# A change to a kernel

A Trainium2 kernel in raw Bass. Each change is traced through the code before it is run; then its result is given, and at the end why.

## The inputs

From the reference program:

~~~python
kernel_name = 'mk_metaformer_d4_conv_nchw256_r4_406051'
~~~

The reference program's inputs, by name, type and shape:

~~~text
x: float32 [8, 64, 16, 16]
L0_conv_Wq: float32 [64, 64]
L0_conv_bq: float32 [64]
L0_conv_Wk: float32 [64, 64]
L0_conv_bk: float32 [64]
L0_conv_Wv: float32 [128, 64]
L0_conv_bv: float32 [128]
L0_conv_Wf: float32 [64, 64]
L0_conv_bf: float32 [64]
L0_conv_bn_gamma: float32 [64]
L0_conv_bn_beta: float32 [64]
L0_conv_bn_mean: float32 [64]
L0_conv_bn_var: float32 [64]
L0_ffn_router_w: float32 [8, 64]
L0_ffn_w1: float32 [8, 64, 64]
L0_ffn_b1: float32 [8, 64]
L0_ffn_w2: float32 [8, 64, 64]
L0_ffn_b2: float32 [8, 64]
L1_conv_qkv_w: float32 [192, 64]
L1_conv_qkv_b: float32 [192]
L1_conv_fc_w: float32 [4, 4]
L1_conv_fc_b: float32 [4]
L1_conv_ln_g: float32 [16]
L1_conv_ln_b: float32 [16]
L1_conv_proj_w: float32 [64, 64]
L1_conv_proj_b: float32 [64]
L1_ffn_gate_w: float32 [64, 16]
L1_ffn_gate_b: float32 [16]
L1_ffn_w1: float32 [16, 64, 128]
L1_ffn_w2: float32 [16, 64, 128]
L1_ffn_w3: float32 [16, 128, 64]
L2_conv_phi_w: float32 [24, 256]
L2_conv_phi_b: float32 [24]
L2_conv_rms_w: float32 [256]
L2_conv_alpha_pre: float32 [1]
L2_conv_alpha_post: float32 [1]
L2_conv_alpha_res: float32 [1]
L2_conv_conv_w: float32 [64, 64, 3, 3]
L2_conv_conv_b: float32 [64]
L2_ffn_router_w: float32 [8, 64]
L2_ffn_w1: float32 [8, 64, 64]
L2_ffn_b1: float32 [8, 64]
L2_ffn_w2: float32 [8, 64, 64]
L2_ffn_b2: float32 [8, 64]
L3_conv_codebook: float32 [256, 64]
L3_ffn_gate_w: float32 [64, 8]
L3_ffn_gate_b: float32 [8]
L3_ffn_W1: float32 [8, 64, 128]
L3_ffn_b1: float32 [8, 128]
L3_ffn_W2: float32 [8, 128, 64]
L3_ffn_b2: float32 [8, 64]
~~~

## The kernel

This version passes the check below. Parts that the changes do not touch are left out, as marked.

~~~python
import concourse.bass as bass
from concourse import mybir
from contextlib import ExitStack
B, C, H, W = 8, 64, 16, 16
P = 128
NT = B * H * W // P
HALF = NT // 2
NPIX = H * W
DILS = (1, 2, 4, 8)
PADX = 8
CODES = 256
EPS_C, EPS_T = 1e-6, 1e-5
MOE = [dict(E=8, D2=64, act="gelu", skip=True, norm=True, swiglu=False),
       dict(E=16, D2=128, act="silu", skip=False, norm=True, swiglu=True),
       dict(E=8, D2=64, act="gelu", skip=True, norm=True, swiglu=False),
# ... lines 16 to 22 stand in the diff
    "r": [("rw0", P, 8), ("rw1", P, 16), ("rw2", P, 8), ("rw3", P, 8), ("gb1", P, 16), ("gb3", P, 8),
          ("b1_0", P, 4), ("b1_2", P, 4), ("b1_3", P, 8), ("b2_0", 16, 64), ("b2_2", 16, 64), ("b2_3", 16, 64),
          ("rank8", P, 8), ("rank16", P, 16)],
    "l1": [("qkvw", P, 192), ("qkvb", P, 192), ("shift", P, 8 * P), ("fcrep", P, 4), ("fcb", P, 64), ("fcmask", P, 64),
           ("lng", P, 1), ("lnb", P, P), ("projw", P, 64), ("projb", P, 64)],
    "l2": [("samebatch", P, P), ("phi", 64, 96), ("rms", 64, 4), ("phib", P, 24), ("alpha", P, 24),
           ("convw", P, 576), ("convb", P, 64), ("cbT", P, CODES), ("first64", P, 1)],
    "w2": [("w2_0", P, 256), ("w2_2", P, 256)],
    "m0": [("w1_0", P, 512)],
    "m1": [("w1_1", P, 2048), ("wu_1", P, 2048), ("w2_1", P, 1024)],
    "m2": [("w1_2", P, 512)],
    "m3": [("w1_3", P, 1024), ("w2_3", P, 512)],
}
STAGED = ("m0", "m1", "m2", "m3")
WSCALE = 64.0
# ... lines 38 to 51 stand in the diff
def pack_columns(spec):
    at, where = 0, {}
    for name, rows, cols in spec:
        where[name] = (at, rows, cols)
        at += cols
    return where, at
def metaformer(nc: bass.Bass, dram, codebook, out):
    fp32, fp16, i32, u32 = mybir.dt.float32, mybir.dt.float16, mybir.dt.int32, mybir.dt.uint32
    ALU = mybir.AluOpType
    ACT = mybir.ActivationFunctionType
    AX = mybir.AxisListType.X
    ctx = ExitStack()
    with ctx:
        def sb(name, shape, dt=fp32):
            return ctx.enter_context(nc.sbuf_tensor(name, shape, dt))
        def sem(name):
            return ctx.enter_context(nc.semaphore(name))
        packs, K = {}, {}
        kvx_mem = sb("kvx_mem", [P, 3 * (NT + 2 * PADX) * 2 * C])
# ... lines 71 to 76 stand in the diff
            else:
                packs[pk] = sb("pack_" + pk, [P, width])[:, :]
            for name, (at, rows, cols) in where.items():
                K[name] = packs[pk][0:rows, at:at + cols]
        where, width = pack_columns(HALF_PACK)
        packs["half"] = sb("pack_half", [P, width], fp16)[:, :]
        for name, (at, rows, cols) in where.items():
            K[name] = packs["half"][0:rows, at:at + cols]
        at, _, cols = where["sel0"]
        K["sel0_rows"] = packs["half"][0:P, at:at + cols]
        WH, WL = {}, {}
        for _, name in SPLIT + [("", "mix"), ("", "projs")]:
# ... lines 89 to 91 left out
        res = sb("res", [P, NT, C])
        base = sb("base", [P, NT, C])
        xn = sb("xn", [P, NT, C])
        xt = sb("xt", [P, NT, 2, C], fp16)
        xs = sb("xs", [P, NT * P], fp16)
# ... lines 97 to 99 left out
        veps = sb("veps", [P, 64])
        rstd = sb("rstd", [P, 64])
        seed = sb("seed", [P, 64], i32)
        step_part = sb("step_part", [P, 64])
# ... lines 104 to 109 stand in the diff
        kvs = sb("kvs", [P, 64])
        gsum = sb("gsum", [P, 4])
        lg_mem = sb("lg_mem", [P, NT * 72])
        bdc = lg_mem[:, 0:512].rearrange("p (j b c) -> p j b c", j=4, b=16)
        bdg = lg_mem[:, 512:1024].rearrange("p (j b c) -> p j b c", j=4, b=16)
        eg = big[:, 2048:3072].rearrange("p (j n) -> p j n", j=4)
        qkg = big[:, 3072:4096].rearrange("p (j n) -> p j n", j=4)
# ... lines 117 to 120 left out
        q1 = sb("q1", [P, NT, C])
        kvx = kvx_mem[:, :].rearrange("p (r x a c) -> p r x a c", r=3, a=2, c=C)
# ... lines 123 to 126 left out
        lm = sb("lm", [P, P])
        ls = sb("ls", [P, P])
        stk = q1
        mix = sb("mix", [64 * 2, 64])
# ... lines 131 to 136 stand in the diff
        zrow = sb("zrow", [1, 512], fp16)
        xsum = sb("xsum", [P, 64])
        pooled = sb("pooled", [P, 64])
        pooledT = sb("pooledT", [64, P])
# ... lines 141 to 147 left out
        cb2 = big[:, 1024:1024 + CODES]
# ... lines 149 to 154 left out
        zq = kvx_mem[:, NT * CODES:NT * (CODES + C)].rearrange("p (t c) -> p t c", c=C)
# ... lines 156 to 162 left out
        cT = sb("cT", [P, NT * P], fp16)
# ... lines 164 to 171 left out
        acc_out = big[:, 0:512].rearrange("p (a n) -> p a n", a=2)
        b2low = sb("b2low", [16, 65])
        b2both = sb("b2both", [16, 64], fp16)
        bank = [ctx.enter_context(nc.psum_tensor(f"bank{i}", [P, 512], fp32)) for i in range(8)]
# ... lines 176 to 182 stand in the diff
            "logit_product logit_summed value_product tap_row_summed kv1_out kv1_in shift_out shift_in att_sub att_exp mix_set mix_out pb_out pbias_in "
            "cent_ready fsq_ready proj_out "
            "pads_set stack_T stack_act xsum_ready pool_out phis_ready poolT_in co_out cz_ready "
# ... lines 186 to 192 stand in the diff
        def spreads(m):
            return chunks * sum(units[a] for a in SPREAD if a < m)
        def added_before(m):
            return chunks * sum(units[a] for a in DIRECT if a < m)
        def low_on_pool(m, k):
            return MOE[m]["swiglu"] or k % 2 == 1
        def lows(m, k, pool):
# ... lines 200 to 205 stand in the diff
        slots = [big[:, 768 * n:768 * n + 768] for n in range(6)] + \
                [pool_prod[:, 768 * n:768 * n + 768] for n in range(3)]
        logit_slots = [slots[4 + n % 4] for n in range(4)] + slots[0:4] + [slots[4 + n % 4] for n in range(4)]
        def taps(r, i, a, c0, c1):
            first = kvx[:, r, PADX - DILS[i]:PADX - DILS[i] + NT, a, c0:c1]
            (part, parts), (tile, tiles), (one, cols) = first.ap
            return bass.AP(first.tensor, first.offset,
# ... lines 213 to 219 stand in the diff
                t = slice(4 * c, 4 * c + 4)
                sp.dma_start(out[:, t, :], res[:, t, :]).then_inc(S["stored"], 16)
            sp.wait_ge(S["stored"], 16 * chunks)
        @block.gpsimd
        def _(pool):
            def scale_weights(names):
                for name in names:
                    pool.wait_ge(loaded[PACK_OF[name]], 16)
                    if name not in POOL_SCALED:
                        pool.wait_ge(S["weight_high"], HIGHS.index(name) + 1)
                    nc.gpsimd.tensor_scalar(K[name], K[name], WSCALE, 1.0, ALU.mult, ALU.mult)\
                        .then_inc(S["weight_scaled"], 1)
            def weight_lows(names):
                for name in names:
                    pool.wait_ge(S["weight_high"], HIGHS.index(name) + 1)
                    cols = K[name].shape[1]
                    pool.wait_ge(S["weight_scaled"], POOL_LOWS.index(name) + 1)
                    for at in range(0, cols, SPLIT_COLS):
                        part = slice(at, min(at + SPLIT_COLS, cols))
                        last = nc.gpsimd.tensor_tensor(WL[name][:, part], K[name][:, part], WH[name][:, part],
                                                       ALU.subtract)
                    last.then_inc(S["weight_low_pool"], 1)
            nc.gpsimd.memset(zrow[:, :], 0.0).then_inc(S["consts_set"], 1)
            nc.gpsimd.memset(probe[:, :], 0.0).then_inc(S["consts_set"], 1)
# ... lines 244 to 251 stand in the diff
                for k in range(chunks * units[m]):
                    if low_on_pool(m, k):
                        n = first_unit[m] + k
# ... lines 255 to 266 left out
            scale_weights(["convw", "cbT"])
            weight_lows(["convw", "cbT"])
# ... lines 269 to 275 left out
            nc.gpsimd.tensor_tensor(base[:, :, :], res[:, :, :],
                                    cbs[:, :].unsqueeze(1).broadcast_to([P, NT, C]), ALU.add)\
# ... lines 278 to 280 left out
            nc.gpsimd.tensor_tensor(base[:, :, :], base[:, :, :], fx[:, :, :], ALU.add).then_inc(S["conv_added"], 1)
# ... lines 282 to 289 left out
        def _(act):
            for pk in ("c0", "half", "c1", "m0", "l1", "m2", "w2"):
                act.dma_start(packs[pk], dram[pk]).then_inc(loaded[pk], 16)
            def high(name, c, src=xn):
                act.wait_ge(S["src_ready"], chunks * SPL.index(name) + c + 1)
                nc.scalar.activation(xt[:, 4 * c:4 * c + 4, 0, :], src[:, 4 * c:4 * c + 4, :], ACT.Copy)\
                    .then_inc(S["high_ready"], 1)
            def split(name, between=None):
                src = {"stk": stk, "fln": fx}.get(name, xn)
                for c in range(2 if name in AFTER_MOE else 0, chunks):
                    high(name, c, src)
                if between:
                    between()
                if name in TRN:
                    act.wait_ge(S["halves_T"], 2 * TRN.index(name) + 1)
                    nc.scalar.activation(xs[:, 0:1024], bank[6][:, :].bitcast(fp16), ACT.Copy)\
                        .then_inc(S["chan_act"], 1)
# ... lines 307 to 313 left out
            def load_table(function):
                act.wait_ge(S["consts_set"], 2)
                nc.scalar.activation(probe[:, 1:2], probe[:, 0:1], function)
            def moe(m):
                cfg = MOE[m]
                E = cfg["E"]
# ... lines 320 to 328 left out
                N = chunks * units[m]
                if m == 3:
                    for k in range(N):
# ... lines 332 to 335 left out
                        for dst, done in ((g, "act_out"), (gh, "unit_high")):
                            nc.scalar.activation(dst[:, n % DEPTH, :], bank[k % 4][:, :], ACT.Gelu,
                                                 bias=K["b1_3"][:, k % units[m]:k % units[m] + 1],
                                                 scale=1 / WSCALE).then_inc(S[done], 1)
                    return
                if m in SPREAD:
                    for k in range(N):
# ... lines 343 to 346 left out
                        nc.scalar.activation(g[:, n % DEPTH, :], bank[k % 4][:, :], ACT.Gelu,
                                             bias=K[f"b1_{m}"][:, k % units[m]:k % units[m] + 1],
                                             scale=1 / WSCALE).then_inc(S["act_out"], 1)
# ... lines 350 to 352 left out
                    high(f"ln{2 * m + 2}", 0)
                    high(f"ln{2 * m + 2}", 1)
                    return
                for k in range(N + LAG + 1):
                    n = first_unit[m] + k
                    if k == N - 5:
                        high(f"ln{2 * m + 2}", 0)
                    if k == N - 3:
                        high(f"ln{2 * m + 2}", 1)
                    if k < N:
# ... lines 363 to 365 left out
                        nc.scalar.activation(g[:, n % DEPTH, :], bank[k % 2][:, :], ACT.Silu, scale=1 / WSCALE)\
                            .then_inc(S["act_out"], 1)
                    if HIGH_LAG <= k < N + HIGH_LAG:
                        n -= HIGH_LAG
                        act.wait_ge(S["weighted"], n + 1)
                        nc.scalar.activation(gh[:, n % DEPTH, :], gw[:, n % DEPTH, :], ACT.Copy)\
                            .then_inc(S["unit_high"], 1)
            def weight_high(name):
                if name in POOL_SCALED:
                    act.wait_ge(S["weight_scaled"], POOL_SCALED.index(name) + 1)
                else:
                    act.wait_ge(loaded[PACK_OF[name]], 16)
                nc.scalar.activation(WH[name], K[name], ACT.Copy, scale=1.0 if name in POOL_SCALED else WSCALE)\
# ... lines 379 to 395 stand in the diff
                nc.scalar.activation(qC[:, 4 * j:4 * j + 4, :], bank[6 + j][:, :], ACT.Copy)\
                    .then_inc(S["q_chan"], 1)
            act.wait_ge(S["gmax_ready"], 1)
# ... lines 399 to 402 left out
            split("ln1")
            act.wait_ge(loaded["r"], 16)
            act.wait_ge(S["weight_low_pool"], len(POOL_SCALED))
# ... lines 406 to 408 left out
            split("ln2")
            for n, (i, r) in enumerate(SHIFTS):
                act.wait_ge(S["shift_out"], n + 1)
                for kv in range(2):
                    nc.scalar.activation(kvx[:, r, PADX:PADX + NT, kv, 16 * i:16 * i + 16],
                                         bank[4 + n % 4][:, :].rearrange("p (x a c) -> p x a c", a=2, c=16)[:, :, kv, :],
                                         ACT.Copy).then_inc(S["shift_in"], 1)
# ... lines 416 to 419 left out
            split("stk")
            for h in range(2):
                act.wait_ge(S["cent_ready"], h + 1)
                nc.scalar.activation(fq[:, 8 * h:8 * h + 8, :], fx[:, 8 * h:8 * h + 8, :], ACT.Square)\
                    .then_inc(S["fsq_ready"], 1)
            split("fln")
            split("ln3")
            moe(1)
            load_table(ACT.Exp)
            split("ln4")
            for x in range(NT):
# ... lines 431 to 435 left out
                nc.scalar.activation(stack[:, :, x, :], bank[2 + x % 4][:, 0:3 * P].rearrange("p (r t) -> p r t", r=3),
                                     ACT.Copy).then_inc(S["stack_act"], 1)
            act.wait_ge(S["post_ready"], 1)
            for h in range(2):
                act.wait_ge(S["conv_out"], h + 1)
                nc.scalar.activation(fx[:, 8 * h:8 * h + 8, :], bank[h][:, :].rearrange("p (x c) -> p x c", c=C),
                                     ACT.Copy, scale=sc[:, 5:6]).then_inc(S["conv_scaled"], 1)
# ... lines 443 to 459 left out
        def _(dve):
# ... lines 461 to 468 left out
            def row(ap, n):
                return ap.unsqueeze(1).broadcast_to([ap.shape[0], n] + list(ap.shape[1:]))
            def rsqrt(dst, src, n):
                bits = seed[:, 0:n]
                seq(V.tensor_scalar(bits, src.bitcast(i32), 1, None, ALU.arith_shift_right))
                seq(V.tensor_scalar(dst.bitcast(i32), bits, -1.0, float(0x5F1FFFF9), ALU.mult, ALU.add))
                tmp, part = bits.bitcast(fp32), step_part[:, 0:n]
                seq(V.scalar_tensor_tensor(tmp, dst, -0.703952253, dst, ALU.mult, ALU.mult))
                seq(V.tensor_tensor(tmp, tmp, src, ALU.mult))
                seq(V.scalar_tensor_tensor(dst, tmp, 1.68191391, dst, ALU.add, ALU.mult))
                V.scalar_tensor_tensor(tmp, dst, -1.0, dst, ALU.mult, ALU.mult)
                seq(V.tensor_scalar_mul(part, dst, 3.0 / 8))
                seq(V.tensor_tensor(tmp, tmp, src, ALU.mult))
                seq(V.scalar_tensor_tensor(tmp, tmp, 10.0 / 3, tmp, ALU.add, ALU.mult))
                seq(V.scalar_tensor_tensor(dst, tmp, 5.0, part, ALU.add, ALU.mult))
            def low(name, c, src=xn):
                t = slice(4 * c, 4 * c + 4)
                dve.wait_ge(S["high_ready"], chunks * SPL.index(name) + c + 1)
                V.tensor_tensor(xt[:, t, 1, :], src[:, t, :], xt[:, t, 0, :], ALU.subtract)\
                    .then_inc(S["low_ready"], 1)
            def split(name):
                src = {"stk": stk, "fln": fx}.get(name, xn)
                for c in range(2 if name in AFTER_MOE else 0, chunks):
                    low(name, c, src)
                if name in TRN:
                    dve.wait_ge(S["halves_T"], 2 * TRN.index(name) + 2)
                    V.tensor_copy(xs[:, 1024:2048], bank[7][:, :].bitcast(fp16)).then_inc(S["chan_vec"], 1)
            def stats(src, x0, x1, eps, signal=False):
                for x in range(x0, x1):
                    last = V.bn_stats(bst[:, x, :], src[:, x, :])
                    if x == x0 and signal:
                        last.then_inc(S["norm_begun"], 1)
                seq(last)
                st, t = bst[:, x0:x1, :], slice(x0, x1)
                V.tensor_tensor(mean[:, t], st[:, :, 1], st[:, :, 4], ALU.add)
                V.tensor_tensor(gap[:, t], st[:, :, 1], st[:, :, 4], ALU.subtract)
                seq(V.tensor_tensor(veps[:, t], st[:, :, 2], st[:, :, 5], ALU.add))
                V.tensor_scalar_mul(mean[:, t], mean[:, t], 0.5)
                V.scalar_tensor_tensor(gap[:, t], gap[:, t], 0.25, gap[:, t], ALU.mult, ALU.mult)
                seq(V.tensor_scalar(veps[:, t], veps[:, t], 1.0 / C, eps, ALU.mult, ALU.add))
                seq(V.tensor_tensor(veps[:, t], veps[:, t], gap[:, t], ALU.add))
# ... lines 510 to 514 left out
            def early_norm(step):
# ... lines 516 to 553 left out
                else:
                    x = slice(4 * (step - 22), 4 * (step - 22) + 4)
                    V.tensor_tensor(xn[:, x, :], xn[:, x, :], bc(rstd[:, x], C), ALU.mult).then_inc(S["src_ready"], 1)
# ... lines 557 to 564 left out
            def ln(s, src, eps):
                x0 = 8 if f"ln{s}" in AFTER_MOE else 0
                stats(src, x0, NT, eps, signal=True)
                rsqrt(rstd[:, x0:NT], veps[:, x0:NT], NT - x0)
                normed(src, x0, NT)
                dve.wait_ge(S["src_ready"], chunks * SPL.index(f"ln{s}") + chunks)
                if s == 6:
                    code_distance(0)
                split(f"ln{s}")
# ... lines 574 to 577 left out
            def routing(m):
                cfg = MOE[m]
                E = cfg["E"]
# ... lines 581 to 657 left out
                V.tensor_copy(cT[0:2 * E, 1024:2048], bank[5][0:2 * E, :].bitcast(fp16)).then_inc(S["comb_vec"], 1)
            def moe(m):
                cfg = MOE[m]
                routing(m)
                U = units[m]
                N = chunks * U
# ... lines 664 to 670 left out
            def turned_units(m):
                U, N = units[m], chunks * units[m]
# ... lines 673 to 722 left out
                dve.wait_ge(S["src_ready"], chunks * SPL.index(f"ln{2 * m + 2}") + 2)
# ... lines 724 to 727 left out
            def add_output(m, j):
                U = units[m]
# ... lines 730 to 738 left out
            def gated_units(m):
                U, N, n0 = units[m], chunks * units[m], first_unit[m]
                for k in range(N + LAG + 1):
                    if k < N:
                        dve.wait_ge(S["act_out"], n0 + k + 1)
# ... lines 744 to 756 left out
                    if k == LAG + 2 * U + 24:
                        dve.wait_ge(S["src_ready"], chunks * SPL.index(f"ln{2 * m + 2}") + 2)
                        low(f"ln{2 * m + 2}", 0)
                    if k == LAG + 2 * U + 26:
                        low(f"ln{2 * m + 2}", 1)
                dve.wait_ge(S["out_added"], added_before(m) + N)
            def plain_units(m):
                N, n0 = chunks * units[m], first_unit[m]
                for k in range(N + PLAIN_LAG):
                    if k < N and not low_on_pool(m, k):
                        n = n0 + k
# ... lines 768 to 772 left out
            def mix_weights():
                dve.wait_ge(loaded["l1"], 16)
                seq(V.tensor_tensor(mix[:, :].rearrange("p (t c) -> p t c", c=16),
                                    K["fcmask"].rearrange("p (t c) -> p t c", c=16), bc(K["fcrep"], 16), ALU.mult))
                for h in range(2):
                    q = slice(64 * h, 64 * h + 64)
                    last = V.tensor_tensor(mix[q, :], mix[q, :], K["ident"][q, 64 * h:64 * h + 64], ALU.add)
                seq(last)
            def projection_weights():
                seq(V.tensor_scalar_mul(projs[:, :], K["projw"], K["lng"]))
                for name, a in (("mix", mix[:, :]), ("projs", projs[:, :])):
                    seq(V.tensor_scalar_mul(WH[name], a, WSCALE))
                    V.scalar_tensor_tensor(WL[name], a, WSCALE, WH[name], ALU.mult, ALU.subtract)\
                        .then_inc(S["mix_set"], 1)
            def last_bias():
                V.tensor_scalar_mul(b2both[:, :], K["b2_3"], WSCALE)
                V.tensor_scalar_add(b2low[:, 64:65], K["headmask"][0:16, 0:1], -1.0)
                seq(V.tensor_scalar_mul(b2low[:, 0:64], K["b2_3"], WSCALE))
                V.scalar_tensor_tensor(b2both[:, :], b2both[:, :], b2low[:, 64:65], b2low[:, 0:64], ALU.mult, ALU.add)\
                    .then_inc(S["b2_both"], 1)
            def phi_sums():
                dve.wait_ge(loaded["l2"], 16)
                seq(V.tensor_tensor(phig[:, :, :], K["phi"].rearrange("p (k n) -> p k n", n=4), row(K["rms"], 24),
# ... lines 796 to 802 stand in the diff
                    V.scalar_tensor_tensor(WL[name], K[name], WSCALE, WH[name], ALU.mult, ALU.subtract)\
                        .then_inc(S["weight_low_vec"], 1)
# ... lines 805 to 818 stand in the diff
            qk = qkv[:, :, 0:P].rearrange("p t (a c) -> p t a c", a=2)
            rq = ms[:, :].rearrange("p (t a) -> p t a", a=2)
            for a, dst in ((1, qk[:, :, 1, :]), (0, q1[:, :, :])):
                for t in (slice(0, HALF), slice(HALF, NT)):
                    V.tensor_tensor(dst[:, t, :], qk[:, t, a, :], bc(rq[:, t, a], 64), ALU.mult)\
                        .then_inc(S["qk_normed"], 1)
            seq(V.tensor_scalar_add(small[:, :], K["bnv"], 1e-5))
            rsqrt(bns[:, :], small[:, :], 64)
# ... lines 827 to 832 left out
            dve.wait_ge(S["kv_out"], 1)
            seq(V.tensor_tensor(kvm[:, :, :], bank[4][:, :].rearrange("p (j c) -> p j c", c=P),
                                row(K["headmask"], 4), ALU.mult))
            seq(V.tensor_reduce(kvc[:, :, :], kvm[:, :, :].rearrange("p j (g c) -> p j c g", c=16), AX, ALU.add))
            flat = kvc[:, :, :].rearrange("p j c -> p (j c)")
            V.tensor_tensor(kvs[:, :], flat, flat, ALU.mult).then_inc(S["kv_sq"], 1)
            dve.wait_ge(S["kvn_out"], 1)
            seq(V.tensor_scalar_add(veps[:, :], bank[5][:, 0:64], 1e-8))
            rsqrt(kvs[:, :], veps[:, :], 64)
            seq(V.tensor_tensor(flat, flat, kvs[:, :], ALU.mult))
            seq(V.tensor_reduce(gsum[:, :], kvc[:, :, 8:16], AX, ALU.add))
            blocks = row(bc(K["blockmask"], 8), 4)
# ... lines 845 to 848 left out
            weight_lows(["w2_1", "rw0", "w1_0", "qkvw", "rw1", "rw2"])
            dve.wait_ge(S["gate_out"], 1)
            for j in range(2):
                last = V.tensor_reduce(small[:, 2 * j:2 * j + 2],
                                       bank[2 + j][:, :].rearrange("p (a c) -> p a c", c=NPIX), AX, ALU.max)
            seq(last)
            V.tensor_scalar_mul(small[:, 4:8], small[:, 0:4], -1.0 / 128).then_inc(S["gmax_ready"], 1)
            weight_lows(["w1_2", "rw3"])
# ... lines 857 to 865 left out
            dve.wait_ge(loaded["c1"], 16)
# ... lines 867 to 876 left out
            dve.wait_ge(loaded["r"], 16)
            dve.wait_ge(S["src_ready"], chunks * SPL.index("ln1") + chunks)
# ... lines 879 to 965 left out
            dve.wait_ge(S["src_ready"], chunks * SPL.index("stk") + chunks)
# ... lines 967 to 989 left out
            for c in range(chunks):
                q = slice(16 * c, 16 * c + 16)
                V.tensor_tensor(f3[:, q, :], f3[:, q, :], bc(rstd[:, q], 16), ALU.mult).then_inc(S["src_ready"], 1)
            dve.wait_ge(S["src_ready"], chunks * SPL.index("fln") + chunks)
# ... lines 994 to 1003 left out
            V.tensor_reduce(xsum[:, :], xn[:, :, :].rearrange("p x c -> p c x"), AX, ALU.add).then_inc(S["xsum_ready"], 1)
# ... lines 1005 to 1064 left out
            dve.wait_ge(S["src_ready"], chunks * SPL.index("ln7") + chunks)
# ... lines 1066 to 1068 left out
        def _(pe):
            T = nc.tensor
            ident = K["ident"]
            def transposed(name):
                for j in range(2):
                    if name in AFTER_MOE:
                        pe.wait_ge(S["acc_in"], chunks * SPREAD.index(AFTER_MOE.index(name)) + 3 + j)
                    for x in range(8):
                        if x % 4 == 0:
                            pe.wait_ge(S["low_ready"], chunks * SPL.index(name) + 2 * j + x // 4 + 1)
                        mm = T.transpose(bank[6 + j][:, :].bitcast(fp16)[:, P * x:P * x + P],
                                         xt[:, 8 * j + x, :, :].rearrange("p a c -> p (a c)"), K["identh"])
                    mm.then_inc(S["halves_T"], 1)
            def chan_ready(name):
                pe.wait_ge(S["chan_act"], TRN.index(name) + 1)
                pe.wait_ge(S["chan_vec"], TRN.index(name) + 1)
            def project(dst, x, name):
                T.matmul(dst, xs[:, P * x:P * x + P], WH[name], start=True, stop=False)
                return T.matmul(dst, xs[:, P * x:P * x + P], WL[name], start=False, stop=True)
            def keep_warm(n, unused=7):
                for _ in range(n):
                    T.matmul(bank[unused][:, :], xs[:, 0:P], xs[:, 0:512], start=True, stop=True)
            def warm_for_norm(s, n):
                pe.wait_ge(S["norm_begun"], s + 1)
                keep_warm(n, unused=2)
            def split_weights(name):
                if name in POOL_LOWS:
                    pe.wait_ge(S["weight_low_pool"], POOL_LOWS.index(name) + 1)
                else:
                    pe.wait_ge(S["weight_low_vec"], VEC_LOWS.index(name) + 1)
            def moe(m):
                cfg = MOE[m]
                E, U = cfg["E"], units[m]
                sel = K["sel3" if m == 3 else "sel0"]
                N = chunks * U
                n0 = first_unit[m]
                ahead = 0 if cfg["swiglu"] else 1
                early_units = 2 if cfg["swiglu"] else 4
                def first(k):
# ... lines 1108 to 1118 left out
                    for name, dst in names:
                        T.matmul(dst[:, :], WH[name][:, P * un:P * un + P], x, start=True, stop=False)
                        mm = T.matmul(dst[:, :], WL[name][:, P * un:P * un + P], x, start=False, stop=True)
                    mm.then_inc(S["h_out"], 1)
# ... lines 1123 to 1128 left out
                def second(k):
# ... lines 1130 to 1138 left out
                    for part, a in ((gh, 0), (gl, 1)):
# ... lines 1140 to 1142 left out
                        for t in range(4):
                            for b, w in ((0, WH), (1, WL)):
                                mm = T.matmul(out_bank[:, 64 * t:64 * t + 64],
# ... lines 1146 to 1150 left out
                    mm.then_inc(S["second_out"], 1)
                def tile_pairs(ap):
                    return ap.rearrange("p (u h k) -> p h u k", h=2, k=P)
                def turned_second(k):
# ... lines 1155 to 1165 left out
                    for h in range(2):
                        mm = T.matmul(acc[64 * h:64 * h + 64, 0:256], K[f"w2_{m}"][:, 64 * un:64 * un + 64],
                                      tile_pairs(gw[:, n % DEPTH, :])[:, h], start=False, stop=(un == U - 1),
                                      skip_group_check=True)
                    mm.then_inc(S["second_out"], 1)
                def turn_back(c):
                    done = SPREAD.index(m) * chunks + c
                    pe.wait_ge(S["acc_copied"], done + 1)
                    for u in range(2):
                        mm = T.transpose(bank[6 + c % 2][:, 256 + P * u:256 + P * u + P],
                                         acc_out[:, c % 2, P * u:P * u + P], ident)
                    mm.then_inc(S["acc_T"], 1)
# ... lines 1178 to 1180 left out
                else:
                    split_weights(f"w1_{m}")
                    pe.wait_ge(loaded["w2"], 16)
                for x in range(NT):
                    mm = project(bank[5][:, E * x:E * x + E], x, f"rw{m}")
                mm.then_inc(S["logits_out"], 1)
                for k in range(early_units):
                    first(k)
                keep_warm(12)
                if m in SPREAD:
                    for j in range(2):
                        pe.wait_ge(S["comb_ready"], 2 * SPREAD.index(m) + j + 1)
                        for x in range(8):
                            mm = T.transpose(bank[4 + j][0:2 * E, :].bitcast(fp16)[:, P * x:P * x + P],
                                             c2[:, 8 * j + x, 0:2 * E], K["identh"])
                        mm.then_inc(S["comb_T"], 1)
                    keep_warm(6)
# ... lines 1198 to 1208 left out
                if m in SPREAD:
                    pe.wait_ge(S["consts_set"], 5)
# ... lines 1211 to 1222 left out
                    turn_back(chunks - 1)
                    return
                for k in range(N + LAG):
                    if early_units <= k + ahead < N:
# ... lines 1227 to 1245 stand in the diff
                for e in range(2):
                    for h in range(2):
                        tt = 2 * (2 * j + e) + h
                        mm = T.matmul(bank[4][64 * h:64 * h + 64, P * j:P * j + P], qkv[:, tt, 64:128],
                                      qkv[:, tt, 128:256], start=(j == 0 and e == 0), stop=(j == 3 and e == 1),
                                      skip_group_check=True)
            mm.then_inc(S["kv_out"], 1)
            for i in range(HALF):
                if i % 4 == 0:
                    pe.wait_ge(S["qk_normed"], 3 + i // 4)
                if i == 4:
                    pe.wait_ge(S["kv_sq"], 1)
                    T.matmul(bank[5][:, 0:64], K["headmean"], kvs[:, :], start=True, stop=True)\
                        .then_inc(S["kvn_out"], 1)
                mm = T.transpose(bank[6 + i // 4][:, P * (i % 4):P * (i % 4) + P],
                                 q1[:, 2 * i:2 * i + 2, :], ident)
                if i % 4 == 3:
                    mm.then_inc(S["q_T"], 1)
            pe.wait_ge(S["q_chan"], 2)
            keep_warm(14, unused=7)
            for n, (bd, b0) in enumerate(((bdg, 2), (bdc, 0))):
                pe.wait_ge(S["heads_ready"], n + 1)
                for j in range(4):
                    mm = T.matmul(bank[b0 + j // 2][:, 256 * (j % 2):256 * (j % 2) + 256], bd[:, j, :, :].rearrange("p a c -> p (a c)"),
                                  qC[:, 2 * j:2 * j + 2, :], start=True, stop=True)
                mm.then_inc(S["gate_out"], 1)
            keep_warm(10, unused=7)
            pe.wait_ge(S["gated"], 4)
            pe.wait_ge(S["wf_in"], 1)
            for j in range(2):
                for x in range(8):
                    for h in range(2):
                        q = slice(64 * h, 64 * h + 64)
                        mm = T.matmul(bank[j][q, 64 * x:64 * x + 64],
                                      qkg[q, :, :].rearrange("p j (y x) -> p (j y) x", x=W)[:, :, 8 * j + x],
                                      wfs[q, :], start=True, stop=True, skip_group_check=True)
                mm.then_inc(S["wf_out"], 1)
            warm_for_norm(1, 20)
            transposed("ln1")
            moe(0)
            warm_for_norm(2, 14)
            transposed("ln2")
            pe.wait_ge(S["mix_set"], 2)
            T.matmul(bank[4][:, 0:64], K["lnb"][0:64, :], K["projw"][0:64, :], start=True, stop=True)\
                .then_inc(S["pb_out"], 1)
            chan_ready("ln2")
            split_weights("qkvw")
            for n in range(8):
                if n >= 4:
                    pe.wait_ge(S["kv1_in"], n - 3)
                for e in range(2):
                    mm = project(bank[n % 4][:, 192 * e:192 * e + 192], 2 * n + e, "qkvw")
                mm.then_inc(S["kv1_out"], 1)
            keep_warm(8, unused=5)
# ... lines 1300 to 1308 left out
            keep_warm(10, unused=3)
            pe.wait_ge(S["logit_product"], 4)
            products = big[:, 0:3072].rearrange("p (i g c) -> p i g c", i=4, c=8)
            for c in range(8):
                mm = T.matmul(bank[0][:, 0:384], ident, products[:, :, :, c], start=(c == 0), stop=(c == 7))
            mm.then_inc(S["logit_summed"], 1)
            for m in range(9):
                pe.wait_ge(S["value_product"], m + 1)
                for s in range(3):
                    mm = T.matmul(bank[2 + m // 3][:, 0:256], ident, slots[m % 6][:, 256 * s:256 * s + 256],
                                  start=(m % 3 == 0 and s == 0), stop=(m % 3 == 2 and s == 2))
                mm.then_inc(S["tap_row_summed"], 1)
            for name, weight, done in (("stk", "mix", "mix_out"), ("fln", "projs", "proj_out")):
                if name == "stk":
                    keep_warm(8, unused=5)
# ... lines 1324 to 1328 left out
                for x in range(NT):
                    mm = project(bank[x // 8][:, 64 * (x % 8):64 * (x % 8) + 64], x, weight)
                mm.then_inc(S[done], 1)
# ... lines 1332 to 1335 left out
            pe.wait_ge(S["low_ready"], chunks * SPL.index("ln4") + chunks)
# ... lines 1337 to 1359 left out
            for x in range(NT):
                pe.wait_ge(S["stack_act"], x + 1)
                for x0, x1 in ((max(x - 1, 0), min(x + 2, 8)), (max(x - 1, 8), min(x + 2, NT))):
                    if x0 >= x1:
                        continue
                    dst = bank[x0 // 8][:, 64 * (x0 % 8):64 * (x0 % 8) + 64 * (x1 - x0)]
                    for r in range(3):
                        for w in (WH, WL):
                            taps = w["convw"][:, 192 * r + 64 * (x0 - x + 1):192 * r + 64 * (x1 - x + 1)]
                            mm = T.matmul(dst, stack[:, r, x, :], taps, start=False, stop=(x == NT - 1),
                                          skip_group_check=True)
                if x in (8, NT - 1):
                    mm.then_inc(S["conv_out"], 1)
            warm_for_norm(5, 18)
            transposed("ln5")
            moe(2)
            warm_for_norm(6, 14)
            transposed("ln6")
            chan_ready("ln6")
            split_weights("cbT")
            pe.wait_ge(S["consts_set"], 3)
            for n in range(8):
                if n >= 4:
                    pe.wait_ge(S["nd_ready"], 2 * (n - 3))
                for x in (2 * n, 2 * n + 1):
# ... lines 1385 to 1387 left out
                    for w in (WH, WL):
                        mm = T.matmul(dst, xs[:, P * x:P * x + P], w["cbT"], start=False, stop=(w is WL))
                mm.then_inc(S["dot_out"], 1)
            warm_for_norm(7, 16)
            transposed("ln7")
            moe(3)
def kernel(**inputs):
    import numpy as np
    import concourse.bacc as bacc
    from concourse.bass_utils import run_bass_kernel_spmd
    v = {k: np.asarray(a) for k, a in inputs.items()}
    two = lambda a: np.concatenate([a, a], axis=0)
    every = lambda a: np.broadcast_to(a, (P,) + a.shape)
# ... lines 1401 to 1412 stand in the diff
    parts["rank8"] = every(np.arange(8, 0, -1, dtype=np.float32))
    parts["rank16"] = every(np.arange(16, 0, -1, dtype=np.float32))
    for m, s in ((0, "L0_ffn_"), (2, "L2_ffn_")):
        parts[f"rw{m}"] = two(v[s + "router_w"].T)
        parts[f"w1_{m}"] = two(v[s + "w1"].transpose(1, 0, 2).reshape(64, 512))
        parts[f"b1_{m}"] = v[s + "b1"].reshape(4, P).T
        parts[f"w2_{m}"] = v[s + "w2"].reshape(4, P, 64).transpose(1, 0, 2).reshape(P, 256)
        parts[f"b2_{m}"] = two(v[s + "b2"])
    parts["rw1"], parts["gb1"] = two(v["L1_ffn_gate_w"]), every(v["L1_ffn_gate_b"])
    parts["w1_1"] = two(v["L1_ffn_w1"].transpose(1, 0, 2).reshape(64, 2048))
    parts["wu_1"] = two(v["L1_ffn_w2"].transpose(1, 0, 2).reshape(64, 2048))
    parts["w2_1"] = v["L1_ffn_w3"].transpose(1, 0, 2).reshape(P, 1024)
    parts["rw3"], parts["gb3"] = two(v["L3_ffn_gate_w"]), every(v["L3_ffn_gate_b"])
    parts["w1_3"] = two(v["L3_ffn_W1"].transpose(1, 0, 2).reshape(64, 1024))
    parts["b1_3"] = v["L3_ffn_b1"].T
    parts["w2_3"] = v["L3_ffn_W2"].transpose(1, 0, 2).reshape(P, 512)
    parts["b2_3"] = two(v["L3_ffn_b2"])
    parts["qkvw"], parts["qkvb"] = two(v["L1_conv_qkv_w"].T), every(v["L1_conv_qkv_b"])
    b, y = np.arange(P) // H, np.arange(P) % H
    shift = [(b[:, None] == b[None, :]) & (y[:, None] == y[None, :] + r * d) for d in DILS for r in (-1, 1)]
    parts["shift"] = np.stack(shift, axis=1).astype(np.float32).reshape(P, 8 * P)
    parts["fcrep"] = two(np.repeat(v["L1_conv_fc_w"].T, 16, axis=0))
    parts["fcb"] = every(np.repeat(v["L1_conv_fc_b"], 16))
    ch = np.arange(64) % 16
    parts["fcmask"] = two((ch[:, None] == ch[None, :]).astype(np.float32))
    parts["lng"] = np.tile(v["L1_conv_ln_g"], 8)[:, None]
    parts["lnb"] = np.broadcast_to(np.tile(v["L1_conv_ln_b"], 8)[:, None], (P, P))
    parts["projw"], parts["projb"] = two(v["L1_conv_proj_w"].T), every(v["L1_conv_proj_b"])
    parts["samebatch"] = (b[:, None] == b[None, :]).astype(np.float32)
    parts["phi"] = v["L2_conv_phi_w"].reshape(24, 4, 64).transpose(2, 0, 1).reshape(64, 96)
    parts["rms"] = v["L2_conv_rms_w"].reshape(4, 64).T
    parts["phib"] = every(v["L2_conv_phi_b"])
    parts["alpha"] = every(np.concatenate([np.repeat(v["L2_conv_alpha_" + n], k)
                                           for n, k in (("pre", 4), ("post", 4), ("res", 16))]))
    parts["convw"] = two(v["L2_conv_conv_w"].transpose(1, 2, 3, 0)[:, :, ::-1, :].reshape(64, 576))
    parts["convb"] = every(v["L2_conv_conv_b"])
    parts["cbT"] = two(v["L3_conv_codebook"].T)
    parts["first64"] = (np.arange(P) < 64).astype(np.float32)[:, None]
# ... lines 1451 to 1456 left out
        parts[name] = (np.tile(np.arange(E), 2)[:, None] == expert[None, :]) * size
# ... lines 1458 to 1465 left out
    for pk, spec in PACKS.items():
# ... lines 1467 to 1477 left out
~~~

## The check

Each version is built for the chip and then run in the instruction-level simulator with its race detector on. The run must end, and the outputs must be finite and agree with the reference within bounds. A version can fail by a data race, a semaphore race, a deadlock, NaN or inf, wrong values, a read of memory that it has not written, or a refusal by the build. The simulator fills memory that was never written with NaN and refuses most reads of bytes that still belong to an earlier tile. The race detector takes semaphore waits and drains, with what follows from them, as order. Queue order serves between TensorE's matmuls and transposes, except in the row-tile case below; on another engine it does not order a compute instruction's write after an earlier compute instruction's read, whatever the distance. It also counts as data races, when nothing orders them, two engines on one PSUM bank and 32-partition quadrant, reads included; two matmuls from different row tiles of one tiling mode into one bank and quadrant; and two Pool instructions in which different Q7 cores both read or both write the same 16 partitions, the cores being counted from each operand's start partition. A wait on an engine's compute instruction covers its earlier compute instructions. Most reads of SBUF or PSUM bytes last written under another tensor's name are refused, padding included.

## Change 1, to the kernel above

~~~diff
--- before.py
+++ after.py
@@ -16,7 +16,8 @@
        dict(E=8, D2=128, act="gelu", skip=False, norm=False, swiglu=False)]
 PACKS = {
     "x": [("xT", P, NT * C)],
-    "c0": [("wqkv", P, 256), ("bqkv", P, 256), ("ident", P, P), ("headmask", P, 128),
+    "xc": [("xC", P, NT * C)],
+    "c0": [("wqkv", P, 256), ("center", P, P), ("bqkv", P, 256), ("ident", P, P), ("headmask", P, 128),
            ("headmean", P, P), ("blockmask", P, 16), ("wf", P, 64), ("bf", P, 64), ("bng", P, 64), ("bnb", P, 64),
            ("bnm", P, 64), ("bnv", P, 64)],
     "c1": [("xR", P, NT * C)],
@@ -38,14 +39,14 @@
 CSCALE = 16.0
 SPREAD = [0, 2]
 DIRECT = [1, 3]
-SPLIT = [("c0", "wqkv"), ("r", "rw0"), ("m0", "w1_0"), ("l1", "qkvw"), ("r", "rw1"), ("m1", "w1_1"),
+SPLIT = [("r", "rw0"), ("m0", "w1_0"), ("l1", "qkvw"), ("r", "rw1"), ("m1", "w1_1"),
          ("m1", "wu_1"), ("m1", "w2_1"), ("l2", "convw"), ("r", "rw2"), ("m2", "w1_2"), ("l2", "cbT"),
          ("r", "rw3"), ("m3", "w1_3"), ("m3", "w2_3")]
 SPLIT_COLS = 512
 PACK_OF = {name: pk for pk, name in SPLIT}
-HIGHS = ["wqkv", "w1_1", "wu_1", "w2_1", "rw0", "w1_0", "qkvw", "rw1", "rw2", "w1_2", "rw3", "w1_3", "w2_3",
+HIGHS = ["w1_1", "wu_1", "w2_1", "rw0", "w1_0", "qkvw", "rw1", "rw2", "w1_2", "rw3", "w1_3", "w2_3",
          "convw", "cbT"]
-POOL_SCALED = ["wqkv", "w1_1", "wu_1"]
+POOL_SCALED = ["w1_1", "wu_1"]
 POOL_LOWS = POOL_SCALED + ["convw", "cbT"]
 VEC_LOWS = [name for name in HIGHS if name not in POOL_LOWS]
 HALF_PACK = [("identh", P, P), ("rowshift", P, 3 * P), ("sel0", 16, 4 * P), ("sel3", 16, 8 * P)]
@@ -71,6 +72,8 @@
         staged_at = NT * 256
         for pk, spec in PACKS.items():
             where, width = pack_columns(spec)
+            if pk == "xc":
+                continue
             if pk in STAGED:
                 packs[pk] = kvx_mem[:, staged_at:staged_at + width]
                 staged_at += width
@@ -104,6 +107,8 @@
         qkv = kvx_mem[:, 0:NT * 256].rearrange("p (t c) -> p t c", c=256)
         big = sb("big", [P, 2 * 2304])
         qC = sb("qC", [P, HALF, P])
+        packs["xc"] = base[:, :, :].rearrange("p t c -> p (t c)")
+        K["xC"] = packs["xc"]
         ms = sb("ms", [P, 32])
         kvm = sb("kvm", [P, 4, P])
         kvc = sb("kvc", [P, 4, 16])
@@ -131,6 +136,7 @@
         projs = sb("projs", [P, 64])
         pbias = sb("pbias", [P, 64])
         fx = sb("fx", [P, NT, C])
+        wc = fx[:, 0:4, :].rearrange("p t c -> p (t c)")
         fq = qC[:, :, :].rearrange("p i (t c) -> p (i t) c", c=C)
         stack = kvx_mem[:, 0:3 * NT * P // 2].bitcast(fp16).rearrange("p (r x t) -> p r x t", r=3, t=P)
         probe = sb("probe", [1, 2])
@@ -176,7 +182,7 @@
         loaded = {pk: sem("loaded_" + pk) for pk in packs}
         S = {n: sem(n) for n in (
             "vec_step src_ready high_ready low_ready halves_T chan_act chan_vec weight_scaled weight_high weight_low_pool weight_low_vec "
-            "consts_set qkv_out qkv_in sq_ready qk_normed q_T q_chan kv_out kv_sq "
+            "consts_set centred wc_in qkv_out qkv_in sq_ready qk_normed q_T q_chan kv_out kv_sq "
             "norm_begun kvn_out heads_ready gate_out gmax_ready gexp_ready gated wf_in wf_out "
             "logits_out sub_ready exp_ready comb_ready comb_T comb_act comb_vec b2_ready "
             "h_out act_out cb_out weighted out_added routed b2_both acc_copied acc_T skip_added unit_high unit_low_vec unit_low_pool second_out acc_in "
@@ -186,7 +192,7 @@
             "ce_ready post_ready bias_added conv_out conv_scaled conv_added cb_sq norm_out norm_set z_squared zz_ready dot_out nd_ready max_ready idx_ready gathered0 gathered1 gathered2 gathered3 stored").split()}
         block = ctx.enter_context(nc.Block())
         chunks = 4
-        SPL = ["ln0", "ln1", "ln2", "stk", "fln", "ln3", "ln4", "ln5", "ln6", "ln7"]
+        SPL = ["ln1", "ln2", "stk", "fln", "ln3", "ln4", "ln5", "ln6", "ln7"]
         TRN = [x for x in SPL if x != "ln4"]
         units = [m["E"] * m["D2"] // P for m in MOE]
         first_unit = [chunks * sum(units[:m]) for m in range(4)]
@@ -200,6 +206,7 @@
             before = sum(low_on_pool(a, b) == pool for a in DIRECT if a < m for b in range(chunks * units[a]))
             return before + sum(low_on_pool(m, b) == pool for b in range(k + 1))
         AFTER_MOE = ("ln2", "ln4", "ln6")
+        QKV_TILES = [0, 8, 2, 10, 4, 12, 6, 14]
         LOGIT_ORDER = [(r, i) for r in (1, 0, 2) for i in range(4)]
         SUMMED_BY_TENSOR = 0
         SHIFTS = [(i, r) for r in (0, 2) for i in range(4)]
@@ -213,7 +220,7 @@
                            [[part, parts], [DILS[i] * tile, 3], [tile, tiles], [one, cols]])
         @block.sync
         def _(sp):
-            for pk in ("x", "r", "m1", "l2", "m3"):
+            for pk in ("x", "xc", "r", "m1", "l2", "m3"):
                 sp.dma_start(packs[pk], dram[pk]).then_inc(loaded[pk], 16)
             for c in range(chunks):
                 sp.wait_ge(S["out_added"], added_before(3) + units[3] * (c + 1))
@@ -244,8 +251,6 @@
             nc.gpsimd.memset(minus[:, :], -WSCALE / 2).then_inc(S["consts_set"], 1)
             nc.gpsimd.memset(cT[:, :], 0.0).then_inc(S["consts_set"], 1)
             nc.gpsimd.memset(b2s[:, :, :], 0.0).then_inc(S["consts_set"], 1)
-            scale_weights(["wqkv"])
-            weight_lows(["wqkv"])
             scale_weights(["w1_1", "wu_1"])
             weight_lows(["w1_1", "wu_1"])
             def unit_lows(m):
@@ -379,17 +384,18 @@
                     .then_inc(S["weight_high"], 1)
             def square(n):
                 act.wait_ge(S["qkv_in"], n + 1)
-                nc.scalar.activation(big[:, 256 * n:256 * n + 256].rearrange("p (t c) -> p t c", c=P),
-                                     qkv[:, 2 * n:2 * n + 2, 0:P], ACT.Square).then_inc(S["sq_ready"], 1)
-            weight_high("wqkv")
-            split("ln0")
+                t = QKV_TILES[n]
+                nc.scalar.activation(big[:, P * t:P * t + 256].rearrange("p (t c) -> p t c", c=P),
+                                     qkv[:, t:t + 2, 0:P], ACT.Square).then_inc(S["sq_ready"], 1)
+            act.wait_ge(S["centred"], 1)
+            nc.scalar.activation(wc[:, :], bank[5][:, 0:256], ACT.Copy).then_inc(S["wc_in"], 1)
             weight_high("w1_1")
             square(0)
             square(1)
             weight_high("wu_1")
             for n in range(2, 8):
                 square(n)
-            for name in HIGHS[3:]:
+            for name in HIGHS[2:]:
                 weight_high(name)
             for j in range(2):
                 act.wait_ge(S["q_T"], j + 1)
@@ -796,7 +802,8 @@
                                     ALU.mult))
                 V.tensor_reduce(phis[:, :], phig[:, :, :], AX, ALU.add).then_inc(S["phis_ready"], 1)
             dve.wait_ge(loaded["x"], 16)
-            ln(0, K["xT"].rearrange("p (t c) -> p t c", c=C), EPS_C)
+            stats(K["xT"].rearrange("p (t c) -> p t c", c=C), 0, NT, EPS_C, signal=True)
+            rsqrt(rstd[:, 0:NT], veps[:, 0:NT], NT)
             def weight_lows(names):
                 for name in names:
                     dve.wait_ge(S["weight_high"], HIGHS.index(name) + 1)
@@ -805,14 +812,17 @@
             dve.wait_ge(loaded["c0"], 16)
             for n in range(8):
                 dve.wait_ge(S["qkv_out"], n + 1)
-                V.scalar_tensor_tensor(qkv[:, 2 * n:2 * n + 2, :],
-                                       bank[n % 4][:, :].rearrange("p (t c) -> p t c", c=256), 1 / WSCALE,
-                                       row(K["bqkv"], 2), ALU.mult, ALU.add).then_inc(S["qkv_in"], 1)
-                if n in (4, 6, 7):
-                    n0, n1 = {4: (0, 3), 6: (3, 6), 7: (6, 8)}[n]
-                    dve.wait_ge(S["sq_ready"], n1)
-                    last = V.tensor_reduce(veps[:, 4 * n0:4 * n1],
-                                           big[:, 256 * n0:256 * n1].rearrange("p (t c) -> p t c", c=64), AX, ALU.add)
+                t0 = QKV_TILES[n]
+                for e in range(2):
+                    last = V.scalar_tensor_tensor(qkv[:, t0 + e, :], bank[n % 4][:, 256 * e:256 * e + 256],
+                                                  rstd[:, t0 + e:t0 + e + 1], K["bqkv"], ALU.mult, ALU.add)
+                last.then_inc(S["qkv_in"], 1)
+                if n in (4, 5, 7):
+                    for tiles in {4: (0,), 5: (8,), 7: (4, 12)}[n]:
+                        dve.wait_ge(S["sq_ready"], {0: 3, 8: 4, 4: 7, 12: 8}[tiles])
+                        last = V.tensor_reduce(veps[:, 2 * tiles:2 * tiles + 8],
+                                               big[:, P * tiles:P * tiles + 512].rearrange("p (t c) -> p t c", c=64),
+                                               AX, ALU.add)
             seq(last)
             seq(V.tensor_scalar(veps[:, 0:32], veps[:, 0:32], 1.0 / 64, 1e-8, ALU.mult, ALU.add))
             rsqrt(ms[:, :], veps[:, 0:32], 32)
@@ -1227,19 +1237,26 @@
                         first(k + ahead)
                     if k >= LAG:
                         second(k - LAG)
+            pe.wait_ge(S["consts_set"], 4)
+            for _ in range(18):
+                T.matmul(bank[6][:, :], cT[:, 0:P], cT[:, 0:512], start=True, stop=True)
+            pe.wait_ge(loaded["c0"], 16)
+            T.matmul(bank[5][:, 0:256], K["center"], K["wqkv"], start=True, stop=True).then_inc(S["centred"], 1)
+            pe.wait_ge(loaded["xc"], 16)
+            pe.wait_ge(S["wc_in"], 1)
+            for n in range(0, 8, 2):
+                if n >= 4:
+                    pe.wait_ge(S["qkv_in"], n - 2)
+                for e in range(2):
+                    for h in range(2):
+                        q, t = slice(64 * h, 64 * h + 64), QKV_TILES[n] + e
+                        mm = T.matmul(bank[n % 4 + h][:, 256 * e:256 * e + 256], K["xC"][q, P * t:P * t + P], wc[q, :],
+                                      start=True, stop=True)
+                        if e == 1:
+                            mm.then_inc(S["qkv_out"], 1)
             pe.wait_ge(loaded["half"], 16)
-            for _ in range(16):
-                T.matmul(bank[2][:, 0:3 * P], K["identh"], K["rowshift"], start=True, stop=True)
-            transposed("ln0")
-            chan_ready("ln0")
-            split_weights("wqkv")
-            for n in range(8):
-                if n >= 4:
-                    pe.wait_ge(S["qkv_in"], n - 3)
-                for e in range(2):
-                    mm = project(bank[n % 4][:, 256 * e:256 * e + 256], 2 * n + e, "wqkv")
-                mm.then_inc(S["qkv_out"], 1)
-            keep_warm(22, unused=5)
+            for _ in range(22):
+                T.matmul(bank[5][:, :], cT[:, 0:P], cT[:, 0:512], start=True, stop=True)
             for j in range(4):
                 if j % 2 == 0:
                     pe.wait_ge(S["qk_normed"], j // 2 + 1)
@@ -1401,12 +1418,14 @@
     x = v["x"]
     parts = {"ident": np.eye(P, dtype=np.float32)}
     parts["xT"] = x.reshape(2, 4, C, 2, P).transpose(4, 1, 3, 0, 2).reshape(P, NT * C)
+    parts["xC"] = parts["xT"].reshape(P, 2, HALF, C).transpose(1, 3, 2, 0).reshape(P, HALF * P)
     parts["xR"] = x.transpose(0, 2, 3, 1).reshape(P, NT * C)
     parts["wqkv"] = two(np.concatenate([v["L0_conv_Wq"].T, v["L0_conv_Wk"].T, v["L0_conv_Wv"].T], axis=1))
     parts["bqkv"] = every(np.concatenate([v["L0_conv_bq"], v["L0_conv_bk"], v["L0_conv_bv"]]))
     head = np.arange(64) // 8
     parts["headmask"] = two((head[:, None] == np.arange(128)[None, :] // 16).astype(np.float32))
     parts["headmean"] = (np.arange(P)[:, None] // 8 == np.arange(P)[None, :] // 8).astype(np.float32) / np.float32(8)
+    parts["center"] = np.kron(np.eye(2), np.eye(64) - 1 / 64).astype(np.float32)
     parts["wf"] = two(v["L0_conv_Wf"].T)
     for name, src in (("bf", "bf"), ("bng", "bn_gamma"), ("bnb", "bn_beta"), ("bnm", "bn_mean"), ("bnv", "bn_var")):
         parts[name] = every(v["L0_conv_" + src])
~~~

### Trace

1. Hunks in order.
- PACKS: a new pack `xc` with `xC`, and `center` added to `c0` (P columns).
- Name lists: `wqkv` leaves SPLIT, HIGHS and POOL_SCALED, so it no longer has WH/WL tensors.
- Pack loop: `xc` is skipped. It is later placed in `base`, and `K["xC"]` is that view.
- `wc` is a view of `fx[:, 0:4, :]`, 256 fp32 columns.
- Semaphores: `centred` and `wc_in` are new. SPL loses `ln0`. QKV_TILES is new.
- sync: a DMA of `xc`. Pool: the `wqkv` scaling and low part go.
- ACT: `square` indexes by QKV_TILES, `wc` is copied from bank 5, and `split("ln0")` goes.
- DVE: only `stats` and `rsqrt` remain of ln0. The evacuation scales by `rstd`, and the square sums are regrouped.
- PE: warm matmuls read `cT` (bank 6), then a centring matmul, then row-tiled projections into banks 0 to 3, then warm matmuls that read `cT` into bank 5. `transposed("ln0")` goes.
- Host: `xC` and `center` are built.

2. Name lists. HIGHS is now w1_1, wu_1, w2_1, and so on, and `HIGHS[2:]` starts at w2_1. Pool scales w1_1 (`weight_scaled` 1), wu_1 (2), convw (3), cbT (4). POOL_LOWS gives the same positions. `weight_high` for w1_1 waits for 1 and for wu_1 waits for 2. VEC_LOWS keeps its order. These counts agree.

3. Host layout. `xT` is [P, 16·64]. Reshape to (P, 2, 8, 64) and transpose (1,3,2,0) gives partition 64h+c and column 128t+p, for tile 8h+t. PE reads `K["xC"][q, P * t:P * t + P]` with t = QKV_TILES[n]+e. For n=0, 2, 4, 6 that is t = 0, 2, 4, 6 plus e. The h=1 result is tile 8+t, in bank n%4+1, and DVE trip n+1 uses QKV_TILES[n+1] = 8, 10, 12, 14 with that bank. They match.

4. Centring. `center` is symmetric, block diagonal I−1/64, and `wqkv` holds two copies, so each half of `wc` is the centred weight. `rstd·(x·wc)+bqkv` equals the normalised projection with no WSCALE factor, and none is applied. `rstd` is a [P,1] fp32 scalar. There is one PSUM tensor input and a two-dimensional SBUF bias. All are legal for VectorE.

5. Row tiles and PSUM. h=0 uses rows 0–63 and banks 0 or 2. h=1 uses rows 64–127 and banks 1 or 3. Do two row tiles ever share a bank? For n=0: banks 0, 1; n=2: 2, 3; n=4: 0, 1; n=6: 2, 3. Each bank keeps one h. At n=4 PE waits for `qkv_in` 2, which covers banks 0 and 1; at n=6 it waits for 4, which covers 2 and 3. `qkv_out` rises 1 (h=0), then 2 (h=1). The Trainium skill's TensorE page says matmuls start and complete in program order, so the counts name the right bank.

6. Square sums. n=4 reduces tiles 0–3, made by trips 0 and 2, and waits for `sq_ready` 3. n=5 reduces tiles 8–11, from trips 1 and 3, and waits for 4. n=7 reduces tiles 4–7 (waits 7) and 12–15 (waits 8). ACT passes `square(0)`, `square(1)`, `weight_high("wu_1")`, then `square(2)` on `qkv_in` 3; DVE has already posted 5 there. No cycle: `centred` needs only the c0 load and constants, and `wc_in` needs only `centred`.

7. Views. `base` is written by the xc DMA and read by PE after `pe.wait_ge(loaded["xc"], 16)`. The printed Pool write of `base` belongs to the late convolution; waits before it are partly left out. `fx` is written by ACT for `wc` and read after `wc_in`. Bank 5 is read by ACT before `wc_in`, so PE's later warm matmuls into it are ordered.

8. Start of PE. `pe.wait_ge(S["consts_set"], 4)`: the order is zrow 1, probe 2, minus 3, cT 4, b2s 5. The `cT` columns 0:512 are set before the 18 warm matmuls. The move to `cT` gives them written operands. `loaded["half"]` is waited for later, before any use of `identh`. This closes.

9. Removed block: what else depended on ln0? `norm_begun` still gets its first increment from `stats(..., signal=True)`, so `warm_for_norm(1, 20)` counts properly. The removed `split("ln0")` also did these writes:
`nc.scalar.activation(xs[:, 0:1024], bank[6][:, :].bitcast(fp16), ACT.Copy)` and `V.tensor_copy(xs[:, 1024:2048], ...)`.
They were the first writes of `xs`. Does anything read `xs` before ln1's version of them?

10. `keep_warm` is `T.matmul(bank[unused][:, :], xs[:, 0:P], xs[:, 0:512], start=True, stop=True)`. The change replaces `keep_warm(22, unused=5)` by a `cT` loop. After it, unchanged, stand `pe.wait_ge(S["q_chan"], 2)` and `keep_warm(14, unused=7)`, then `keep_warm(10, unused=7)`, then `warm_for_norm(1, 20)`, and only then `transposed("ln1")`.

11. When is `xs[:, 0:512]` now first written? ACT's `split("ln1")` waits `act.wait_ge(S["halves_T"], 2 * TRN.index(name) + 1)`, with TRN.index("ln1") = 0, so 1. `halves_T` is raised only in `transposed`, whose first call is now for ln1, behind all 44 warm matmuls on the same PE queue. So this write cannot come before `keep_warm(14)` on any schedule.

12. Is `xs` set by anything else? It is its own tensor, `sb("xs", [P, NT * P], fp16)`, not a pack and no DMA target. The five constant memsets are zrow, probe, minus, cT and b2s. No printed instruction other than the two split copies writes it. Some ACT and DVE lines are left out; none of the printed names or waits points to an `xs` initialisation there, and before the change ln0 made one unnecessary.

13. Consequence. The first of the 14 warm matmuls takes both its stationary and moving operands from SBUF that was never written, filled with NaN. That the result goes to the unused bank 7 does not remove the read.

14. Space. `center` adds 512 bytes per partition, while the WH/WL pair of wqkv, if fp16 as the other halves are used, frees about 1 KiB; `xc` and `wc` add none. No growth.

15. Weighing. Layout, banks, semaphores and square grouping close. One fault stands, certain on every schedule: `keep_warm(14, unused=7)` reads `xs` before any write, because its first writer left with ln0. NaN would be the form the bytes take, but the cause is a read of never-written memory. The forecast is a failure on that read.

Verdict before the run: it reads memory that it has not written, or goes out of bounds (chance of passing: 9 in 100).

### Result

The version read memory that it had not written, or went out of bounds.

~~~text
RuntimeError: Attempt to read data for sbuf tensor xs (id: 51) accessed memory that's uninitialized
~~~

## Trying a fix

Steps 10 to 13 found this: the uninitialized `xs` (id: 51) of the message is what `keep_warm(14, unused=7)` reads. The 10 and 20 matmuls after it share the slip. All three need the already zeroed `cT`; clearing `xs` would add a write and a count.

~~~diff
--- before.py
+++ after.py
@@ -1096,10 +1096,10 @@
                 T.matmul(dst, xs[:, P * x:P * x + P], WH[name], start=True, stop=False)
                 return T.matmul(dst, xs[:, P * x:P * x + P], WL[name], start=False, stop=True)
-            def keep_warm(n, unused=7):
+            def keep_warm(n, unused=7, src=xs):
                 for _ in range(n):
-                    T.matmul(bank[unused][:, :], xs[:, 0:P], xs[:, 0:512], start=True, stop=True)
+                    T.matmul(bank[unused][:, :], src[:, 0:P], src[:, 0:512], start=True, stop=True)
             def warm_for_norm(s, n):
                 pe.wait_ge(S["norm_begun"], s + 1)
-                keep_warm(n, unused=2)
+                keep_warm(n, unused=2, src=cT if s == 1 else xs)
             def split_weights(name):
                 if name in POOL_LOWS:
@@ -1280,5 +1280,5 @@
                     mm.then_inc(S["q_T"], 1)
             pe.wait_ge(S["q_chan"], 2)
-            keep_warm(14, unused=7)
+            keep_warm(14, unused=7, src=cT)
             for n, (bd, b0) in enumerate(((bdg, 2), (bdc, 0))):
                 pe.wait_ge(S["heads_ready"], n + 1)
@@ -1287,5 +1287,5 @@
                                   qC[:, 2 * j:2 * j + 2, :], start=True, stop=True)
                 mm.then_inc(S["gate_out"], 1)
-            keep_warm(10, unused=7)
+            keep_warm(10, unused=7, src=cT)
             pe.wait_ge(S["gated"], 4)
             pe.wait_ge(S["wf_in"], 1)
~~~

PE has already waited for `consts_set` 4, so `cT` is written before these reads. The next writes to `cT` likely follow `comb_T`, raised later on PE, which orders them behind the warm matmuls. From `moe(0)` on, `xs` likely holds the halves of ln1. No count, bank or space changes. The remaining risk is a second fault hidden by the early stop, in left-out uses of `base`, `fx` or `xn`. Chance of passing: 77 in 100.

The patched version passed the check.

The pass confirms that operands written before use close the fault; the patched version was not run on a chip. The patch cures it: `cT` really is zeroed before these reads, and no wait is added. It gives up nothing of the change. Clearing `xs` in Pool's memsets is another place. The try was wrong that this must add a count: a memset of `xs` placed before the one of `cT` needs none, because the wait for `consts_set` 4 covers Pool's earlier instructions. That `comb_T` orders the next `cT` writes, and that `xs` holds ln1 from `moe(0)`, rests on left-out lines. None of the three hunks was tested alone.

## Why change 1 failed

The rule comes from the check: a matmul's read of memory that the version has not written fails, even where the result is unused. Before the change, `split("ln0")` wrote both halves of the buffer, and `chan_ready("ln0")` on PE ordered those writes before every later warm matmul.

On a chip the matmuls would multiply leftover bytes into banks 7 and 2 with `start=True`, results that nothing uses; by the code only the checker objects (not run).

The trace in hindsight. Steps 10 and 11 decided it, by placing the warm matmuls before the first `transposed`. Recounted: the `qkv_in` waits 2 and 4, the `sq_ready` waits 3, 4, 7 and 8, the tile order of `QKV_TILES` and the Pool name positions 1 to 4 all agree. Step 12 rested partly on left-out lines, for no other writer of `xs`; the message settles that no write came before the read. Step 7 left open the waits before the late write of `base`; the patched version keeps those lines and passes, so that doubt closes for the check. Step 14 assumed fp16 for the split halves.

To carry over. When a change removes a stage that was the first writer of a shared buffer, list every later read of that buffer, filler matmuls whose result is unused included, and find the new first write before each.
